# A change to a kernel

A Trainium2 kernel in raw Bass. Each change is traced through the code before it is run; then its result is given, and at the end why.

## The inputs

From the reference program:

~~~python
kernel_name = 'mk_flamingo_gated_d1_seqx_r8_a310d7'
~~~

The reference program's inputs, by name, type and shape:

~~~text
x: float32 [64, 64, 128]
ctx_1024: float32 [64, 64, 128]
g_xattn: float32 [1]
g_ffn: float32 [1]
L0_xattn_Wq: float32 [1024, 128]
L0_xattn_Wk: float32 [1024, 128]
L0_xattn_Wv: float32 [1024, 128]
L0_xattn_Wu: float32 [128, 1024]
L0_xattn_bu: float32 [128]
L0_xattn_qn_w: float32 [64]
L0_xattn_qn_b: float32 [64]
L0_xattn_kn_w: float32 [64]
L0_xattn_kn_b: float32 [64]
L0_ffn_Wg: float32 [128, 8]
L0_ffn_W1: float32 [8, 128, 512]
L0_ffn_b1: float32 [8, 512]
L0_ffn_W2: float32 [8, 512, 128]
L0_ffn_b2: float32 [8, 128]
L0_ffn_Ws1: float32 [128, 512]
L0_ffn_bs1: float32 [512]
L0_ffn_Ws2: float32 [512, 128]
L0_ffn_bs2: float32 [128]
~~~

## The kernel

This version passes the check below. Parts that the changes do not touch are left out, as marked.

~~~python
import concourse.bass as bass
from concourse import mybir
from contextlib import ExitStack
F32 = mybir.dt.float32
F32R = mybir.dt.float32r
BF16 = mybir.dt.bfloat16
I32 = mybir.dt.int32
U32 = mybir.dt.uint32
ALU = mybir.AluOpType
ACT = mybir.ActivationFunctionType
AX = mybir.AxisListType
P = 128
B, S, D = 64, 64, 128
HEADS, HD = 16, 64
INNER = HEADS * HD
TOKENS = B * S
TILES = TOKENS // P
PAIRS = HEADS // 2
E, FF = 8, 512
NX = E + 1
CH = FF // P
GT = 4
GROUPS = TILES // GT
GN = GT * P
ROW = D + 1
REGION = TOKENS + P
SPARE = 8
NT = 72
LN_EPS = 1e-5
TOPK_EPS = 1e-9
SHARED = 0.1
def flamingo_block(nc, x, ctx, g_xattn, g_ffn, wqT, wkT, wvT, wuT, bu, qn_w, qn_b, kn_w, kn_b,
# ... lines 33 to 36 left out
    with ExitStack() as stack:
        def sb(name, shape, dt=F32):
            return stack.enter_context(nc.sbuf_tensor(name, shape, dt))
        def bank(name):
            return stack.enter_context(nc.psum_tensor(name, [P, 512], F32))
        def sem(name):
            return stack.enter_context(nc.semaphore(name))
        x_res = sb("x_res", [P, TILES, D])
# ... lines 45 to 53 left out
        wide = sb("wide", [P, 4, INNER])
# ... lines 55 to 74 left out
        ident = sb("ident", [P, P])
        expo = sb("expo", [P, 2, HEADS])
        eps = sb("eps", [P, 2, HEADS])
# ... lines 78 to 84 left out
        w1_raw = sb("w1_raw", [P, NX, FF])
        w1_hi = sb("w1_hi", [P, NX, FF], F32R)
        w1_lo = sb("w1_lo", [P, NX, FF], F32R)
# ... lines 88 to 90 left out
        BC = E * (FF + D) // P
# ... lines 92 to 95 left out
        rows = late[:, 0:2 * 2 * GT * ROW].rearrange("p (u c j n) -> p u c j n", u=2, c=2, j=GT)
# ... lines 97 to 113 left out
        gT = sb("gT", [P, 2, GN], F32R)
        gT_hi, gT_lo = gT[:, 0, :], gT[:, 1, :]
        act = wide[:, 0:2, :].rearrange("p a n -> p (a n)").rearrange("p (c n) -> p c n", c=CH)
        gb6 = sb("gb6", [P, GT, 6])
        gmv = sb("gmv", [P, GT, 2])
        gve = sb("gve", [P, GT])
        grs = sb("grs", [P, GT])
        gidx = sb("gidx", [P, GT, 8], U32)
        chosen = sb("chosen", [P, 2, GT, E], BF16)
        total = sb("total", [P, E], BF16)
        run = sb("run", [P, 2, E])
# ... lines 125 to 130 left out
        tok_i = sb("tok_i", [P, 2, TILES], I32)
        before = sb("before", [P, P], BF16)
        ones_b = sb("ones_b", [P, P], BF16)
# ... lines 134 to 154 left out
        ps = [bank(f"ps{i}") for i in range(8)]
        const_in, wq_in, wu_in, ffw_in = sem("const_in"), sem("wq_in"), sem("wu_in"), sem("ffw_in")
# ... lines 157 to 167 left out
            sem(n) for n in ("s_done", "mx_ready", "sub_ready", "exp_ready", "sum_ready", "rinv_ready", "p_ready"))
        pt_done, pt0_ready, pt1_ready = sem("pt_done"), sem("pt0_ready"), sem("pt1_ready")
        o_done, o_ready, y_done, y_read, x1_ready = (sem(n) for n in ("o_done", "o_ready", "y_done", "y_read", "x1_ready"))
        f_bn, f_mv, f_ve, f_rs, f_xn, f_row = (sem(n) for n in ("f_bn", "f_mv", "f_ve", "f_rs", "f_xn", "f_row"))
        f_t, f_hi, f_lo, f_lg, f_dve, f_exp, f_ab = (sem(n) for n in ("f_t", "f_hi", "f_lo", "f_lg", "f_dve", "f_exp", "f_ab"))
        f_ab2, f_c, rows3_ready = sem("f_ab2"), sem("f_c"), sem("rows3_ready")
        f_rank, f_slot, f_sent, h_done, act_ready, fy_done, f_x2 = (
            sem(n) for n in ("f_rank", "f_slot", "f_sent", "h_done", "act_ready", "fy_done", "f_x2"))
        ffw_ready, bias_in, bias_prep, bias_ready, gp_const, pad_ready, run0 = (
            sem(n) for n in ("ffw_ready", "bias_in", "bias_prep", "bias_ready", "gp_const", "pad_ready", "run0"))
        sc_step, sched_ready, padded = sem("sc_step"), sem("sched_ready"), sem("padded")
        r_in = [sem(f"r_in{k}") for k in range(4)]
# ... lines 180 to 184 left out
        routed = nc.dram_tensor("routed", [E * REGION + SPARE * P, ROW], F32, kind="Internal").ap()
        bias1 = nc.dram_tensor("bias1", [3, E * FF], BF16, kind="Internal").ap()
        bias2 = nc.dram_tensor("bias2", [3, E * D], BF16, kind="Internal").ap()
        results = nc.dram_tensor("results", [2 * TOKENS + 2 * E * P, D], F32, kind="Internal").ap()
        block = stack.enter_context(nc.Block())
        STEADY = range(2, TILES - 2)
        def steps(eng, step):
            for s in range(-2, STEADY.start):
                step(s, s % 2, s)
            with eng.Fori(0, len(STEADY) // 2) as i:
                for half in range(2):
                    step(2 * i + (STEADY.start + half), half, STEADY.start)
            for s in range(STEADY.stop, TILES + 1):
                step(s, s % 2, s)
        def wait_apart(eng, semaphore, value, *more):
            waits = [(semaphore, value), *more]
            for _, count in waits:
                if not isinstance(count, int):
                    eng.compute_val(count)
            eng.wait_ge(ident_ready, 1)
            for which, count in waits:
                eng.wait_ge(which, count)
        def has(s):
            return 0 <= s < TILES
        def groups(eng, group):
            group(0, 0, False)
            with eng.Fori(0, GROUPS // 2 - 1) as i:
                for half in range(2):
                    group(2 * i + (1 + half), 1 - half, False)
            group(GROUPS - 1, (GROUPS - 1) % 2, True)
        ROUTED = range(4, NT - 4)
        RU = 8
        def row_steps(eng, step):
            for n in range(-2, ROUTED.start):
                step(n, n % 4, n, n + 2)
            with eng.Fori(0, len(ROUTED) // RU) as i:
                for u in range(RU):
                    step(RU * i + (ROUTED.start + u), (ROUTED.start + u) % 4, ROUTED.start, u)
            for n in range(ROUTED.stop, NT + 1):
                step(n, n % 4, n, n - ROUTED.stop)
        def tile_of_sched(what, n):
            return sched_i[0:1, what, n:n + 1] if isinstance(n, int) else sched_i[0:1, what, bass.ds(n, 1)]
        def is_row_tile(n):
            return 0 <= n < NT
        def tile_of(a, t):
            return a[:, t, :] if isinstance(t, int) else a[:, bass.ds(t, 1), :].rearrange("p a d -> p (a d)")
        @block.sync
        def _(sp):
            for c in range(4):
                n = TILES // 4
                sp.dma_start(x_res[:, c * n:(c + 1) * n, :], x_v[:, c * n:(c + 1) * n, :]).then_inc(x_in, 16)
                if c == 0:
                    for t in range(2):
                        sp.dma_start(c_in[:, t, :], ctx_v[:, t, :]).then_inc(c_loaded[t], 16)
                    for n_, w in enumerate((wqT, wkT, wvT)):
                        sp.dma_start(w_raw[:, n_, :], w).then_inc(wq_in, 16)
            sp.dma_start(wu_sb[:, :, :], wuT.rearrange("(c p) n -> p c n", p=P)).then_inc(wu_in, 16)
            sp.dma_start(wg_raw[:, :], wg).then_inc(ffw_in, 16)
            sp.dma_start(w1_raw[:, 0:E, :], w1.rearrange("e h f -> h e f")).then_inc(ffw_in, 16)
            sp.dma_start(w1_raw[:, E, :], ws1).then_inc(ffw_in, 16)
            sp.dma_start(w2_sb[:, 0:E, :, :].rearrange("p e c n -> p (e c) n"),
                         w2.rearrange("e f h -> (e f) h").rearrange("(k p) n -> p k n", p=P)).then_inc(ffw_in, 16)
            sp.dma_start(w2_sb[:, E, :, :], ws2.rearrange("(c p) n -> p c n", p=P)).then_inc(ffw_in, 16)
            sp.dma_start(bs1_sb[:, :], bs1).then_inc(ffw_in, 16)
            with sp.Fori(0, TILES // 2 - 1) as i:
                for half in range(2):
                    sp.compute_val(2 * i + (half + 2))
                    wait_apart(sp, xt_done, 2 * i + (half + 1))
                    sp.dma_start(c_in[:, half, :], ctx_v[:, bass.ds(2 * i + (half + 2), 1), :].rearrange("p a d -> p (a d)")
                                 ).then_inc(c_loaded[half], 16)
            sp.wait_ge(sched_ready, 1)
            sp.wait_ge(pad_ready, 2)
            for e in range(E):
                count = sp.value_load(cnt_i[0:1, e:e + 1], min_val=0, max_val=TOKENS)
                sp.dma_start(routed[bass.ds(count + e * REGION, P), :], pad[:, e, :]).then_inc(padded, 16)
            sp.dma_start(routed[E * REGION:E * REGION + SPARE * P, :].rearrange("(k p) n -> p k n", p=P), pad[:, E:2 * E, :]).then_inc(padded, 16)
            sp.wait_ge(padded, 16 * (E + 1))
            sp.wait_ge(f_sent, 16 * 2 * GT * GROUPS)
            def step(n, q, k, u):
                if is_row_tile(k + 2):
                    row = sp.value_load(tile_of_sched(1, n + 2), min_val=0, max_val=E * REGION + SPARE * P - P)
                    if k + 2 >= 4:
                        sp.wait_ge(r_t, n - 1)
                        sp.wait_ge(r_ix, n - 1)
                    b4 = (q + 2) % 4
                    sp.dma_start(xs_in[:, b4, :], routed[bass.ds(row, P), :]).then_inc(r_in[b4], 16)
            row_steps(sp, step)
            for k in range(4):
                sp.wait_ge(r_sent[k], 16 * (NT // 4))
            res_v = results[0:2 * TOKENS, :].rearrange("(c t p) d -> p c t d", c=2, p=P)
            for g in range(GROUPS):
                if g >= 2:
                    sp.wait_ge(o_b, GT * (g - 1))
                for c in range(2):
                    sp.dma_start(y_in[:, g % 2, c, :, :], res_v[:, c, GT * g:GT * g + GT, :]).then_inc(o_in[g % 2], 16)
            sp.wait_ge(o_stored, 16 * GROUPS)
        @block.scalar
        def _(sc):
# ... lines 283 to 291 left out
            def step(s, par, k):
                if has(k):
                    for j in range(2):
                        sc.wait_ge(qt_done, 2 * s + (j + 1))
                        nc.scalar.activation(qk_T[:, 0, 4 * j:4 * j + 4, :].rearrange("p a n -> p (a n)"), ps[6 + j][:, :],
                                             ACT.Identity, bias=lnw[:, 1:2], scale=lnw[:, 0:1]).then_inc(qT_ready, 1)
                if has(k + 1):
                    if k + 1 >= 1:
                        sc.wait_ge(ss_ready, 2 * s + 2)
                    for j in range(4):
                        sc.wait_ge(proj_done, 4 * s + (5 + j))
                        nc.scalar.activation(sq[:, j // 2, (j % 2) * 512:(j % 2) * 512 + 512], ps[j][:, :],
                                             ACT.Square, scale=HD ** -0.5).then_inc(sq_ready, 1)
                if has(k):
                    if k >= 2:
                        sc.wait_ge(o_done, 2 * s - 2)
                    for j in range(2):
                        sc.wait_ge(v_done, 2 * s + (j + 1))
                        nc.scalar.activation(v_sb[:, par, j * 512:(j + 1) * 512], ps[4 + j][:, :], ACT.Copy).then_inc(v_ready, 1)
                if has(k - 1):
                    sc.wait_ge(pt_done, 2 * s - 1)
                    nc.scalar.activation(prob_T[:, 0:4, :].rearrange("p a n -> p (a n)"), ps[6][:, :], ACT.Copy).then_inc(pt0_ready, 1)
                if has(k):
                    sc.wait_ge(sub_ready, 2 * s + 2)
                    p_all = prob[:, :, :, :].rearrange("p a b n -> p (a b n)")
                    nc.scalar.activation(p_all, p_all, ACT.Exp, scale=HD ** -0.5).then_inc(exp_ready, 1)
                if has(k - 1):
                    if k >= 2:
                        sc.wait_ge(y_done, s - 1)
                    for j in range(2):
                        sc.wait_ge(o_done, 2 * s + (j - 1))
                        nc.scalar.activation(o_T[:, :, j, :], ps[6 + j][:, :].rearrange("p (a n) -> p a n", a=PAIRS),
                                             ACT.Copy).then_inc(o_ready, 1)
                if has(k + 2):
                    sc.wait_ge(xt_done, s + 3)
                    nc.scalar.activation(xc_hi[:, par, :, :].rearrange("p a n -> p (a n)"), ps[6][:, 0:256], ACT.Copy).then_inc(xhi_ready, 1)
            steps(sc, step)
            def group(g, par, last):
                sc.wait_ge(f_t, g + 1)
                nc.scalar.activation(gT_hi, ps[6][:, :], ACT.Copy).then_inc(f_hi, 1)
                sc.wait_ge(f_dve, 15 * g + 2)
                nc.scalar.activation(gp, gp, ACT.Exp).then_inc(f_exp, 1)
                for c in range(CH):
                    sc.wait_ge(h_done, CH * g + (c + 1))
                    nc.scalar.activation(act[:, c, :], ps[c][:, :], ACT.Silu, bias=bs1_sb[:, c:c + 1]).then_inc(act_ready, 1)
            groups(sc, group)
            def row_step(n, q, k, u):
                par = q % 2
                if is_row_tile(k + 2):
                    if k >= 0:
                        sc.wait_ge(r_h, n + 1)
                    sc.wait_ge(r_t, n + 3)
                    nc.scalar.activation(xs_hi[:, par, :], ps[6 + par][:, 0:P], ACT.Copy).then_inc(r_hi, 1)
                if is_row_tile(k + 1):
                    if k + 1 >= 2:
                        sc.wait_ge(r_ta, n)
                    sc.wait_ge(r_h, n + 2)
                    nc.scalar.activation(hid[:, 1 - par, :], ps[1 - par][:, :], ACT.Silu).then_inc(r_act, 1)
                if is_row_tile(k - 1):
                    b4 = (q - 1) % 4
                    sc.wait_ge(r_y, n)
                    if k - 1 >= 4:
                        sc.wait_ge(r_sent[b4], 4 * (n - 1 - b4) if isinstance(n, int) else 4 * (n - (1 + b4)))
                    nc.scalar.activation(yb[:, b4, :], ps[4 + (1 - par)][:, 0:D], ACT.Copy).then_inc(r_yb, 1)
            row_steps(sc, row_step)
# ... lines 357 to 360 left out
        def _(gp_):
# ... lines 362 to 389 left out
            for n in range(3):
                if n > 0:
                    gp_.wait_ge(bias_prep, done)
                    nc.gpsimd.tensor_tensor(b_raw[:, :], b_raw[:, :], b_cols[:, n - 1, :], ALU.subtract).then_inc(bias_prep, 1)
                    done += 1
                    gp_.wait_ge(bias_prep, done)
# ... lines 396 to 401 left out
            for n in range(3):
                at = slice(32 * n, 32 * n + 1)
                gp_.dma_start(b1_parts[at, :, :].rearrange("p e n -> p (e n)"), bias1[n:n + 1, :]).then_inc(bias_ready, 16)
                gp_.dma_start(b2_parts[at, :, :].rearrange("p e n -> p (e n)"), bias2[n:n + 1, :]).then_inc(bias_ready, 16)
            def step(s, par, k):
                if has(k + 2):
                    gp_.wait_ge(mv_ready, s + 3)
                    nc.gpsimd.tensor_tensor(xv_eps[:, :], mv[:, 1:2], eps[:, 0, 0:1], ALU.add).then_inc(xve_ready, 1)
                    gp_.wait_ge(xve_ready, s + 3)
                    nc.gpsimd.tensor_tensor(x_rstd[:, :], xv_eps[:, :], expo[:, 0, 0:1], ALU.pow).then_inc(xrs_ready, 1)
                if has(k + 1):
                    for n in range(2):
                        gp_.wait_ge(ss_ready, 2 * s + (3 + n))
                        nc.gpsimd.tensor_tensor(var_eps[:, n, :], ss[:, n, :], eps[:, n, :], ALU.add).then_inc(ve_ready, 1)
                        gp_.wait_ge(ve_ready, 2 * s + (3 + n))
                        nc.gpsimd.tensor_tensor(rstd[:, n, :], var_eps[:, n, :], expo[:, n, :], ALU.pow).then_inc(rstd_ready, 1)
                if has(k):
                    gp_.wait_ge(rinv_ready, s + 1)
                    pv = prob[:, :, :, :].rearrange("p a b n -> p (a b) n")
                    nc.gpsimd.tensor_tensor(pv, pv, rinv[:, :].unsqueeze(2).to_broadcast([P, 2 * PAIRS, S]), ALU.mult).then_inc(p_ready, 1)
            steps(gp_, step)
            gp_.wait_ge(ffw_in, 6 * 16)
            nc.gpsimd.tensor_copy(w1_hi[:, :, :], w1_raw[:, :, :]).then_inc(ffw_ready, 1)
            nc.gpsimd.tensor_copy(wg_hi[:, :], wg_raw[:, :]).then_inc(ffw_ready, 1)
            gp_.wait_ge(ffw_ready, 2)
            nc.gpsimd.tensor_tensor(w1_lo[:, :, :], w1_raw[:, :, :], w1_hi[:, :, :].bitcast(F32), ALU.subtract).then_inc(ffw_ready, 1)
            nc.gpsimd.tensor_tensor(wg_lo[:, :], wg_raw[:, :], wg_hi[:, :].bitcast(F32), ALU.subtract).then_inc(ffw_ready, 1)
            def norm2(g):
                gp_.wait_ge(f_mv, GT * g + GT)
                nc.gpsimd.tensor_tensor(gve[:, :], gmv[:, :, 1], eps[:, 0, 0:GT], ALU.add).then_inc(f_ve, 1)
                gp_.wait_ge(f_ve, g + 1)
                nc.gpsimd.tensor_tensor(grs[:, :], gve[:, :], expo[:, 0, 0:GT], ALU.pow).then_inc(f_rs, 1)
            def group(g, par, last):
                if not last:
                    norm2(g + 1)
                wait_apart(gp_, f_slot, g + 1, (f_row, 2 * g + 2))
                for c in range(2):
                    for j in range(GT):
                        gp_.indirect_dma_start(out=routed[:, :], out_offset=bass.IndirectOffsetOnAxis(ap=slot[:, par, c, j:j + 1], axis=0),
                                               in_=rows[:, par, c, j, :], in_offset=None).then_inc(f_sent, 16)
            gp_.wait_ge(y_done, TILES)
            nc.gpsimd.memset(pad[:, :, :], 0.0).then_inc(pad_ready, 1)
            gp_.wait_ge(pad_ready, 1)
            nc.gpsimd.tensor_copy(pad[:, :, D].bitcast(I32), i32s[:, 200:200 + 2 * E]).then_inc(pad_ready, 1)
            norm2(0)
            groups(gp_, group)
            def row_step(n, q, k, u):
                if is_row_tile(k - 1):
                    b4 = (q - 1) % 4
                    wait_apart(gp_, r_yb, n)
                    gp_.indirect_dma_start(out=results[:, :], out_offset=bass.IndirectOffsetOnAxis(ap=xs_ix[:, b4:b4 + 1], axis=0),
                                           in_=yb[:, b4, :], in_offset=None).then_inc(r_sent[b4], 16)
            row_steps(gp_, row_step)
        @block.vector
        def _(ve):
            ve.wait_ge(wq_in, 48)
            for n in range(2):
                nc.vector.tensor_reduce(w_mean[:, n, :], w_raw[:, n, :].rearrange("p (h d) -> p h d", h=HEADS), AX.X, ALU.add).then_inc(wprep, 1)
            ve.wait_ge(wprep, 2)
            nc.vector.tensor_scalar(w_mean[:, :, :], w_mean[:, :, :], 1.0 / HD, None, ALU.mult).then_inc(wprep, 1)
            ve.wait_ge(wprep, 3)
            for n in range(2):
# ... lines 464 to 472 left out
            def step(s, par, k):
# ... lines 474 to 519 left out
                if has(k):
                    ve.wait_ge(exp_ready, s + 1)
                    nc.vector.tensor_reduce(sm[:, :], prob[:, :, :, :].rearrange("p a b n -> p (a b) n"), AX.X, ALU.add).then_inc(sum_ready, 1)
                    ve.wait_ge(sum_ready, s + 1)
                    if k >= 1:
                        ve.wait_ge(p_ready, s)
                    nc.vector.reciprocal(rinv[:, :], sm[:, :]).then_inc(rinv_ready, 1)
                if has(k + 2):
                    ve.wait_ge(xhi_ready, s + 3)
                    nc.vector.tensor_tensor(xc_lo[:, par, :, :].rearrange("p a n -> p (a n)"), ps[6][:, 0:256],
                                            xc_hi[:, par, :, :].rearrange("p a n -> p (a n)").bitcast(F32), ALU.subtract).then_inc(xlo_ready, 1)
                if has(k - 1):
                    ve.wait_ge(y_done, s)
                    xs = x_res[:, s - 1, :] if isinstance(s, int) else x_res[:, bass.ds(s - 1, 1), :].rearrange("p a d -> p (a d)")
                    if k >= 2:
                        ve.wait_ge(x1_ready, s - 1)
                    nc.vector.scalar_tensor_tensor(y_tmp[:, :], ps[7][:, 0:D], tg[:, 0:1], tgbu[:, :], ALU.mult, ALU.add).then_inc(y_read, 1)
                    ve.wait_ge(y_read, s)
                    nc.vector.tensor_tensor(xs, xs, y_tmp[:, :], ALU.add).then_inc(x1_ready, 1)
            ve.wait_ge(tgbu_ready, 1)
            steps(ve, step)
            ve.wait_ge(x1_ready, TILES)
            nc.vector.tensor_scalar(tg01[:, :], tg[:, 1:2], SHARED, None, ALU.mult).then_inc(run0, 1)
            nc.vector.memset(run[:, 0, :], 0.0).then_inc(run0, 1)
            nc.vector.memset(rows3[:, :], 0.0).then_inc(run0, 1)
            ve.wait_ge(run0, 3)
            for n in range(3):
                nc.vector.memset(rows3[32 * n:32 * n + 1, :], 1.0).then_inc(rows3_ready, 1)
            nc.vector.tensor_scalar(tgbs2[:, :], tgbs2[:, :], tg01[:, 0:1], None, ALU.mult).then_inc(run0, 1)
            ve.wait_ge(run0, 4)
            ve.wait_ge(gp_const, 5)
            def norm2(g, par, reused=False):
                for j in range(GT):
                    nc.vector.bn_stats(gb6[:, j, :], tile_of(x_res, GT * g + j)).then_inc(f_bn, 1)
                for j in range(GT):
                    wait_apart(ve, f_bn, GT * g + (j + 1))
                    nc.vector.bn_aggr(gmv[:, j, :], gb6[:, j, :]).then_inc(f_mv, 1)
                ve.wait_ge(f_rs, g + 1)
                if reused:
                    ve.wait_ge(f_sent, 2 * GT * 16 * (g - 1))
                for j in range(GT):
                    nc.vector.tensor_scalar(rows[:, par, 0, j, 0:D], tile_of(x_res, GT * g + j), gmv[:, j, 0:1], grs[:, j:j + 1],
                                            ALU.subtract, ALU.mult).then_inc(f_xn, 1)
            def group(g, par, last):
                ve.wait_ge(f_xn, GT * g + GT)
                nc.vector.tensor_copy(rows[:, par, 1, :, 0:D], rows[:, par, 0, :, 0:D]).then_inc(f_row, 1)
                dest = tok_i[:, :, GT * g:GT * g + GT] if isinstance(g, int) else tok_i[:, :, bass.ds(GT * g, GT)]
                nc.vector.tensor_copy(rows[:, par, :, :, D].bitcast(I32), dest).then_inc(f_row, 1)
                ve.wait_ge(f_hi, g + 1)
                nc.vector.tensor_tensor(gT_lo, ps[6][:, :], gT_hi.bitcast(F32), ALU.subtract).then_inc(f_lo, 1)
                ve.wait_ge(f_lg, g + 1)
                lg = ps[7][:, 0:GT * E].rearrange("p (j e) -> p j e", j=GT)
                nc.vector.tensor_reduce(gm, lg, AX.X, ALU.max).then_inc(f_dve, 1)
                ve.wait_ge(f_dve, 15 * g + 1)
                nc.vector.tensor_tensor(gp, lg, gm.unsqueeze(2).to_broadcast([P, GT, E]), ALU.subtract).then_inc(f_dve, 1)
                if not last:
                    norm2(g + 1, 1 - par, not (isinstance(g, int) and g == 0))
                ve.wait_ge(f_exp, g + 1)
                nc.vector.tensor_reduce(gs, gp, AX.X, ALU.add).then_inc(f_dve, 1)
                ve.wait_ge(f_dve, 15 * g + 3)
                nc.vector.reciprocal(gs, gs).then_inc(f_dve, 1)
# ... lines 581 to 586 left out
                for j in range(GT):
                    nc.vector.max_index(gidx[:, j, :], gtop[:, j, :], gp[:, j, :]).then_inc(f_ab, 1)
                nc.vector.tensor_reduce(gs, gtop[:, :, 0:2], AX.X, ALU.add).then_inc(f_dve, 1)
                ve.wait_ge(f_dve, 15 * g + 6)
                nc.vector.tensor_scalar(gs, gs, TOPK_EPS, None, ALU.add).then_inc(f_dve, 1)
                ve.wait_ge(f_dve, 15 * g + 7)
                nc.vector.reciprocal(gs, gs).then_inc(f_dve, 1)
# ... lines 594 to 598 left out
                wt = wtok[:, GT * g:GT * g + GT, :] if isinstance(g, int) else wtok[:, bass.ds(GT * g, GT), :]
                nc.vector.tensor_scalar(wt, gw, tg[:, 1:2], None, ALU.mult).then_inc(f_ab2, 1)
                for c in range(2):
                    nc.vector.tensor_tensor(oh[:, c, :, :], iot[:, :].unsqueeze(1).to_broadcast([P, GT, E]),
                                            gidf[:, :, c].unsqueeze(2).to_broadcast([P, GT, E]), ALU.is_equal).then_inc(f_ab2, 1)
                ve.wait_ge(f_ab2, 3 * g + 3)
                nc.vector.tensor_tensor(chosen[:, 0, :, :], oh[:, 0, :, :], oh[:, 1, :, :], ALU.add).then_inc(f_dve, 1)
                ve.wait_ge(f_dve, 15 * g + 11)
                nc.vector.tensor_copy(chosen[:, 1, 1, :], chosen[:, 0, 0, :]).then_inc(f_dve, 1)
                for j in range(2, GT + 1):
                    ve.wait_ge(f_dve, 15 * g + (10 + j))
                    nc.vector.tensor_tensor(chosen[:, 1, j, :] if j < GT else total[:, :], chosen[:, 1, j - 1, :], chosen[:, 0, j - 1, :],
                                            ALU.add).then_inc(f_dve, 1)
                ve.wait_ge(f_rank, g + 1)
                rk = ps[7][:, 128:128 + GT * E].rearrange("p (j e) -> p j e", j=GT)
                nc.vector.tensor_tensor(rank, rk, run[:, par, :].unsqueeze(1).to_broadcast([P, GT, E]), ALU.add).then_inc(f_c, 1)
                nc.vector.tensor_tensor(run[:, 1 - par, :], ps[7][:, 256:256 + E], run[:, par, :], ALU.add).then_inc(f_c, 1)
                ve.wait_ge(f_c, 6 * g + 2)
                nc.vector.tensor_tensor(rank, rank, ebase[:, :].unsqueeze(1).to_broadcast([P, GT, E]), ALU.add).then_inc(f_c, 1)
                ve.wait_ge(f_c, 6 * g + 3)
                for c in range(2):
                    nc.vector.tensor_tensor(hit[:, c, :, :], oh[:, c, :, :], rank, ALU.mult).then_inc(f_c, 1)
                ve.wait_ge(f_c, 6 * g + 5)
                nc.vector.tensor_reduce(slotf, hit, AX.X, ALU.add).then_inc(f_c, 1)
                ve.wait_ge(f_c, 6 * g + 6)
                nc.vector.tensor_copy(slot[:, par, :, :], slotf).then_inc(f_slot, 1)
                ve.wait_ge(fy_done, g + 1)
                xg = x_res[:, GT * g:GT * g + GT, :] if isinstance(g, int) else x_res[:, bass.ds(GT * g, GT), :]
                xg = xg.rearrange("p j d -> p (j d)")
                nc.vector.scalar_tensor_tensor(y8, ps[4][:, :], tg01[:, 0:1], xg, ALU.mult, ALU.add).then_inc(f_x2, 1)
                ve.wait_ge(f_x2, 2 * g + 1)
                nc.vector.tensor_tensor(xg.rearrange("p (j d) -> p j d", j=GT), y8.rearrange("p (j d) -> p j d", j=GT),
                                        tgbs2[:, :].unsqueeze(1).to_broadcast([P, GT, D]), ALU.add).then_inc(f_x2, 1)
            norm2(0, 0)
            groups(ve, group)
            ve.wait_ge(f_c, 6 * GROUPS)
            chain = [0]
            def link(ins):
                chain[0] += 1
                ins.then_inc(sc_step, 1)
                ve.wait_ge(sc_step, chain[0])
# ... lines 640 to 662 left out
            def row_step(n, q, k, u):
                par = q % 2
                if is_row_tile(k + 1):
                    b4 = (q + 1) % 4
                    ve.wait_ge(r_in[b4], 4 * (n + (1 - b4)) + 16)
                    if k + 1 >= 4:
                        ve.wait_ge(r_sent[b4], 4 * (n + (1 - b4)))
                    nc.vector.tensor_copy(xs_ix[:, b4:b4 + 1], xs_in[:, b4, D:ROW].bitcast(I32)).then_inc(r_ix, 1)
                if is_row_tile(k + 2):
                    ve.wait_ge(r_hi, n + 3)
                    nc.vector.tensor_tensor(xs_lo[:, par, :], ps[6 + par][:, 0:P], xs_hi[:, par, :].bitcast(F32), ALU.subtract).then_inc(r_lo, 1)
                if is_row_tile(k):
                    if k >= 2:
                        ve.wait_ge(r_y, n - 1)
                    ve.wait_ge(r_ta, n + 1)
                    nc.vector.tensor_copy(hid_T[:, par, :], ps[2 + par][:, :]).then_inc(r_aT, 1)
# ... lines 679 to 691 left out
        def _(pe):
# ... lines 693 to 695 left out
            def project(out_bank, par, src, w, cols):
                nc.tensor.matmul(out_bank, xc_hi[:, par, src, :], w_hi[:, w, cols], start=True, stop=False)
                nc.tensor.matmul(out_bank, xc_hi[:, par, src, :], w_lo[:, w, cols], start=False, stop=False)
                return nc.tensor.matmul(out_bank, xc_lo[:, par, src, :], w_hi[:, w, cols], start=False, stop=True)
            def step(s, par, k):
# ... lines 701 to 762 left out
                if has(k + 2):
# ... lines 764 to 771 left out
                    nc.tensor.transpose(ps[6][:, 0:P], xn[:, :], ident[:, :])
                    nc.tensor.transpose(ps[6][:, P:2 * P], c_in[:, par, :], ident[:, :]).then_inc(xt_done, 1)
                if has(k - 1):
                    pe.wait_ge(o_ready, 2 * s)
                    for p in range(PAIRS):
                        last = nc.tensor.matmul(ps[7][:, 0:D], o_T[:, p, :, :].rearrange("p b n -> p (b n)"), wu_sb[:, p, :],
                                                start=(p == 0), stop=(p == PAIRS - 1))
                    last.then_inc(y_done, 1)
            steps(pe, step)
            pe.wait_ge(ffw_ready, 4)
            pe.wait_ge(y_read, TILES)
            def group(g, par, last):
                pe.wait_ge(f_xn, GT * g + GT)
                for j in range(GT):
                    last_ = nc.tensor.transpose(ps[6][:, j * P:(j + 1) * P], rows[:, par, 0, j, 0:D], ident[:, :])
                last_.then_inc(f_t, 1)
                pe.wait_ge(f_lo, g + 1)
                for j in range(GT):
                    for n, (a, w) in enumerate(((gT_lo, wg_lo), (gT_lo, wg_hi), (gT_hi, wg_lo), (gT_hi, wg_hi))):
                        last_ = nc.tensor.matmul(ps[7][:, j * E:(j + 1) * E], a[:, j * P:(j + 1) * P], w[:, :], start=(n == 0), stop=(n == 3))
                last_.then_inc(f_lg, 1)
                for c in range(CH):
                    fs = slice(c * P, (c + 1) * P)
                    nc.tensor.matmul(ps[c][:, :], w1_hi[:, E, fs], gT_hi, start=True, stop=False)
                    nc.tensor.matmul(ps[c][:, :], w1_hi[:, E, fs], gT_lo, start=False, stop=False)
                    nc.tensor.matmul(ps[c][:, :], w1_lo[:, E, fs], gT_hi, start=False, stop=True).then_inc(h_done, 1)
                for c in range(CH):
                    pe.wait_ge(act_ready, CH * g + (c + 1))
                for j in range(GT):
                    for c in range(CH):
                        last_ = nc.tensor.matmul(ps[4][:, j * D:(j + 1) * D], act[:, c, j * P:(j + 1) * P], w2_sb[:, E, c, :],
                                                 start=(c == 0), stop=(c == CH - 1))
                last_.then_inc(fy_done, 1)
                pe.wait_ge(f_dve, 15 * g + 15)
                for j in range(GT):
                    out_j = ps[7][:, 128 + j * E:128 + (j + 1) * E]
                    nc.tensor.matmul(out_j, before[:, :], chosen[:, 0, j, :], start=True, stop=(j == 0))
                    if j > 0:
                        nc.tensor.matmul(out_j, ones_b[:, :], chosen[:, 1, j, :], start=False, stop=True)
                nc.tensor.matmul(ps[7][:, 256:256 + E], ones_b[:, :], total[:, :], start=True, stop=True).then_inc(f_rank, 1)
            groups(pe, group)
            pe.wait_ge(sched_ready, 1)
            pe.wait_ge(bias_ready, 96)
            pe.wait_ge(rows3_ready, 3)
            expert = {}
            def row_step(n, q, k, u):
                par = q % 2
                if is_row_tile(k + 1):
                    e_in = pe.value_load(tile_of_sched(0, n + 1), min_val=0, max_val=E - 1)
                    expert[u + 1] = e_in
                if is_row_tile(k - 1):
                    e_out = expert[u - 1] if u >= 2 else None
                    if e_out is None:
                        e_out = pe.value_load(tile_of_sched(0, n - 1), min_val=0, max_val=E - 1)
                if is_row_tile(k):
                    pe.wait_ge(r_act, n + 1)
                if is_row_tile(k + 1):
                    pe.wait_ge(r_lo, n + 2)
                    h = ps[1 - par][:, :]
                    def of(w):
                        return w[:, bass.ds(e_in, 1), :].rearrange("p a n -> p (a n)")
                    nc.tensor.matmul(h, rows3[:, :], of(b1_parts), start=True, stop=False)
                    nc.tensor.matmul(h, xs_hi[:, 1 - par, :], of(w1_hi), start=False, stop=False)
                    nc.tensor.matmul(h, xs_hi[:, 1 - par, :], of(w1_lo), start=False, stop=False)
                    nc.tensor.matmul(h, xs_lo[:, 1 - par, :], of(w1_hi), start=False, stop=True).then_inc(r_h, 1)
                if is_row_tile(k + 2):
                    b4 = (q + 2) % 4
                    pe.wait_ge(r_in[b4], 4 * (n + (2 - b4)) + 16)
                    nc.tensor.transpose(ps[6 + par][:, 0:P], xs_in[:, b4, 0:D], ident[:, :]).then_inc(r_t, 1)
                if is_row_tile(k - 1):
                    pe.wait_ge(r_aT, n)
                    if not is_row_tile(k):
                        pe.wait_ge(r_yb, n - 2)
                    y = ps[4 + (1 - par)][:, 0:D]
                    nc.tensor.matmul(y, rows3[:, :], b2_parts[:, bass.ds(e_out, 1), :].rearrange("p a n -> p (a n)"), start=True, stop=False)
                    w2e = w2_sb[:, bass.ds(e_out, 1), :, :].rearrange("p a c n -> p (a c) n")
                    for c in range(CH):
                        last_ = nc.tensor.matmul(y, hid_T[:, 1 - par, c * P:(c + 1) * P], w2e[:, c, :], start=False, stop=(c == CH - 1))
                    last_.then_inc(r_y, 1)
                if is_row_tile(k):
                    for c in range(CH):
                        last_ = nc.tensor.transpose(ps[2 + par][:, c * P:(c + 1) * P], hid[:, par, c * P:(c + 1) * P], ident[:, :])
                    last_.then_inc(r_ta, 1)
            row_steps(pe, row_step)
_INS = ['x', 'ctx_1024', 'g_xattn', 'g_ffn', 'L0_xattn_Wq', 'L0_xattn_Wk', 'L0_xattn_Wv', 'L0_xattn_Wu', 'L0_xattn_bu',
        'L0_xattn_qn_w', 'L0_xattn_qn_b', 'L0_xattn_kn_w', 'L0_xattn_kn_b', 'L0_ffn_Wg', 'L0_ffn_W1', 'L0_ffn_b1',
        'L0_ffn_W2', 'L0_ffn_b2', 'L0_ffn_Ws1', 'L0_ffn_bs1', 'L0_ffn_Ws2', 'L0_ffn_bs2']
_TRANSPOSED = ('L0_xattn_Wq', 'L0_xattn_Wk', 'L0_xattn_Wv', 'L0_xattn_Wu')
_BY_HIDDEN_UNIT = ('L0_ffn_bs1',)
def kernel(**inputs):
# ... lines 862 to 866 left out
    for name in _INS:
# ... lines 868 to 874 left out
        args.append(nc.dram_tensor(f"in_{name}", a.shape, mybir.dt.from_np(a.dtype), kind="ExternalInput").ap())
    args.append(nc.dram_tensor("out_x", [B, S, D], F32, kind="ExternalOutput").ap())
# ... lines 877 to 880 left out
~~~

## The check

Each version is built for the chip and then run in the instruction-level simulator with its race detector on. The run must end, and the outputs must be finite and agree with the reference within bounds. A version can fail by a data race, a semaphore race, a deadlock, NaN or inf, wrong values, a read of memory that it has not written, or a refusal by the build. The simulator fills memory that was never written with NaN and refuses most reads of bytes that still belong to an earlier tile. The race detector takes semaphore waits and drains, with what follows from them, as order. Queue order serves between TensorE's matmuls and transposes, except in the row-tile case below; on another engine it does not order a compute instruction's write after an earlier compute instruction's read, whatever the distance. It also counts as data races, when nothing orders them, two engines on one PSUM bank and 32-partition quadrant, reads included; two matmuls from different row tiles of one tiling mode into one bank and quadrant; and two Pool instructions in which different Q7 cores both read or both write the same 16 partitions, the cores being counted from each operand's start partition. A wait on an engine's compute instruction covers its earlier compute instructions. Most reads of SBUF or PSUM bytes last written under another tensor's name are refused, padding included.

## Change 1, to the kernel above

~~~diff
--- before.py
+++ after.py
@@ -114,10 +114,12 @@
         gT = sb("gT", [P, 2, GN], F32R)
         gT_hi, gT_lo = gT[:, 0, :], gT[:, 1, :]
         act = wide[:, 0:2, :].rearrange("p a n -> p (a n)").rearrange("p (c n) -> p c n", c=CH)
-        gb6 = sb("gb6", [P, GT, 6])
-        gmv = sb("gmv", [P, GT, 2])
-        gve = sb("gve", [P, GT])
-        grs = sb("grs", [P, GT])
+        bn6_2 = sb("bn6_2", [P, 6])
+        mv_tile = sb("mv_tile", [P, 2])
+        mv_2 = sb("mv_2", [P, TILES, 2])
+        ve_2 = sb("ve_2", [P, TILES])
+        rstd_2 = sb("rstd_2", [P, TILES])
+        normed = wide[:, 2:4, :].rearrange("p a (j n) -> p a j n", n=D)[:, :, 0:GT, :]
         gidx = sb("gidx", [P, GT, 8], U32)
         chosen = sb("chosen", [P, 2, GT, E], BF16)
         total = sb("total", [P, E], BF16)
@@ -168,11 +170,15 @@
             sem(n) for n in ("s_done", "mx_ready", "sub_ready", "exp_ready", "sum_ready", "rinv_ready", "p_ready"))
         pt_done, pt0_ready, pt1_ready = sem("pt_done"), sem("pt0_ready"), sem("pt1_ready")
         o_done, o_ready, y_done, y_read, x1_ready = (sem(n) for n in ("o_done", "o_ready", "y_done", "y_read", "x1_ready"))
-        f_bn, f_mv, f_ve, f_rs, f_xn, f_row = (sem(n) for n in ("f_bn", "f_mv", "f_ve", "f_rs", "f_xn", "f_row"))
+        agg2_done = sem("agg2_done")
+        bn2_done, mv2_ready, ve2_ready, rstd2_ready = (sem(n) for n in ("bn2_done", "mv2_ready", "ve2_ready", "rstd2_ready"))
+        f_xn, f_row = sem("f_xn"), sem("f_row")
         f_t, f_hi, f_lo, f_lg, f_dve, f_exp, f_ab = (sem(n) for n in ("f_t", "f_hi", "f_lo", "f_lg", "f_dve", "f_exp", "f_ab"))
         f_ab2, f_c, rows3_ready = sem("f_ab2"), sem("f_c"), sem("rows3_ready")
-        f_rank, f_slot, f_sent, h_done, act_ready, fy_done, f_x2 = (
-            sem(n) for n in ("f_rank", "f_slot", "f_sent", "h_done", "act_ready", "fy_done", "f_x2"))
+        f_rank, f_slot, h_done, act_ready, fy_done, f_x2 = (
+            sem(n) for n in ("f_rank", "f_slot", "h_done", "act_ready", "fy_done", "f_x2"))
+        f_sent = [sem("f_sent0"), sem("f_sent1")]
+        w1hi_ready = sem("w1hi_ready")
         ffw_ready, bias_in, bias_prep, bias_ready, gp_const, pad_ready, run0 = (
             sem(n) for n in ("ffw_ready", "bias_in", "bias_prep", "bias_ready", "gp_const", "pad_ready", "run0"))
         sc_step, sched_ready, padded = sem("sc_step"), sem("sched_ready"), sem("padded")
@@ -196,6 +202,14 @@
                     step(2 * i + (STEADY.start + half), half, STEADY.start)
             for s in range(STEADY.stop, TILES + 1):
                 step(s, s % 2, s)
+        W1_COLS = NX * FF
+        W1_SLICE = W1_COLS // len(STEADY) // 32 * 32
+        W1_STEPS = range(STEADY.start, STEADY.stop + 1)
+        w1_raw_cols, w1_hi_cols, w1_lo_cols = (w[:, :, :].rearrange("p e f -> p (e f)") for w in (w1_raw, w1_hi, w1_lo))
+        def w1_slices(s, k):
+            if k == STEADY.stop:
+                return [slice(W1_SLICE * len(STEADY), W1_COLS)]
+            return [bass.ds(W1_SLICE * s - W1_SLICE * STEADY.start, W1_SLICE)]
         def wait_apart(eng, semaphore, value, *more):
             waits = [(semaphore, value), *more]
             for _, count in waits:
@@ -207,11 +221,13 @@
         def has(s):
             return 0 <= s < TILES
         def groups(eng, group):
-            group(0, 0, False)
-            with eng.Fori(0, GROUPS // 2 - 1) as i:
+            for g in range(2):
+                group(g, g, False)
+            with eng.Fori(0, GROUPS // 2 - 2) as i:
                 for half in range(2):
-                    group(2 * i + (1 + half), 1 - half, False)
-            group(GROUPS - 1, (GROUPS - 1) % 2, True)
+                    group(2 * i + (2 + half), half, False)
+            for g in range(GROUPS - 2, GROUPS):
+                group(g, g % 2, g == GROUPS - 1)
         ROUTED = range(4, NT - 4)
         RU = 8
         def row_steps(eng, step):
@@ -228,6 +244,8 @@
             return 0 <= n < NT
         def tile_of(a, t):
             return a[:, t, :] if isinstance(t, int) else a[:, bass.ds(t, 1), :].rearrange("p a d -> p (a d)")
+        def col_of(a, t):
+            return a[:, t:t + 1] if isinstance(t, int) else a[:, bass.ds(t, 1)]
         @block.sync
         def _(sp):
             for c in range(4):
@@ -259,7 +277,8 @@
                 sp.dma_start(routed[bass.ds(count + e * REGION, P), :], pad[:, e, :]).then_inc(padded, 16)
             sp.dma_start(routed[E * REGION:E * REGION + SPARE * P, :].rearrange("(k p) n -> p k n", p=P), pad[:, E:2 * E, :]).then_inc(padded, 16)
             sp.wait_ge(padded, 16 * (E + 1))
-            sp.wait_ge(f_sent, 16 * 2 * GT * GROUPS)
+            for par in range(2):
+                sp.wait_ge(f_sent[par], 16 * GT * GROUPS)
             def step(n, q, k, u):
                 if is_row_tile(k + 2):
                     row = sp.value_load(tile_of_sched(1, n + 2), min_val=0, max_val=E * REGION + SPARE * P - P)
@@ -325,15 +344,23 @@
                 if has(k + 2):
                     sc.wait_ge(xt_done, s + 3)
                     nc.scalar.activation(xc_hi[:, par, :, :].rearrange("p a n -> p (a n)"), ps[6][:, 0:256], ACT.Copy).then_inc(xhi_ready, 1)
+                if k in W1_STEPS:
+                    sc.wait_ge(ffw_in, 6 * 16)
+                    for at in w1_slices(s, k):
+                        nc.scalar.activation(w1_hi_cols[:, at], w1_raw_cols[:, at], ACT.Copy).then_inc(w1hi_ready, 1)
             steps(sc, step)
-            def group(g, par, last):
+            def hi_part(g):
                 sc.wait_ge(f_t, g + 1)
                 nc.scalar.activation(gT_hi, ps[6][:, :], ACT.Copy).then_inc(f_hi, 1)
+            def group(g, par, last):
                 sc.wait_ge(f_dve, 15 * g + 2)
                 nc.scalar.activation(gp, gp, ACT.Exp).then_inc(f_exp, 1)
                 for c in range(CH):
                     sc.wait_ge(h_done, CH * g + (c + 1))
                     nc.scalar.activation(act[:, c, :], ps[c][:, :], ACT.Silu, bias=bs1_sb[:, c:c + 1]).then_inc(act_ready, 1)
+                if not last:
+                    hi_part(g + 1)
+            hi_part(0)
             groups(sc, group)
             def row_step(n, q, k, u):
                 par = q % 2
@@ -403,6 +430,11 @@
                 at = slice(32 * n, 32 * n + 1)
                 gp_.dma_start(b1_parts[at, :, :].rearrange("p e n -> p (e n)"), bias1[n:n + 1, :]).then_inc(bias_ready, 16)
                 gp_.dma_start(b2_parts[at, :, :].rearrange("p e n -> p (e n)"), bias2[n:n + 1, :]).then_inc(bias_ready, 16)
+            def rstd2(t):
+                gp_.wait_ge(mv2_ready, t + 1)
+                nc.gpsimd.tensor_tensor(col_of(ve_2, t), tile_of(mv_2, t)[:, 1:2], eps[:, 0, 0:1], ALU.add).then_inc(ve2_ready, 1)
+                gp_.wait_ge(ve2_ready, t + 1)
+                nc.gpsimd.tensor_tensor(col_of(rstd_2, t), col_of(ve_2, t), expo[:, 0, 0:1], ALU.pow).then_inc(rstd2_ready, 1)
             def step(s, par, k):
                 if has(k + 2):
                     gp_.wait_ge(mv_ready, s + 3)
@@ -415,35 +447,31 @@
                         nc.gpsimd.tensor_tensor(var_eps[:, n, :], ss[:, n, :], eps[:, n, :], ALU.add).then_inc(ve_ready, 1)
                         gp_.wait_ge(ve_ready, 2 * s + (3 + n))
                         nc.gpsimd.tensor_tensor(rstd[:, n, :], var_eps[:, n, :], expo[:, n, :], ALU.pow).then_inc(rstd_ready, 1)
+                if has(k - 2):
+                    rstd2(s - 2)
                 if has(k):
                     gp_.wait_ge(rinv_ready, s + 1)
                     pv = prob[:, :, :, :].rearrange("p a b n -> p (a b) n")
                     nc.gpsimd.tensor_tensor(pv, pv, rinv[:, :].unsqueeze(2).to_broadcast([P, 2 * PAIRS, S]), ALU.mult).then_inc(p_ready, 1)
+                if k in W1_STEPS:
+                    gp_.wait_ge(w1hi_ready, s - 1)
+                    for at in w1_slices(s, k):
+                        nc.gpsimd.tensor_tensor(w1_lo_cols[:, at], w1_raw_cols[:, at], w1_hi_cols[:, at].bitcast(F32), ALU.subtract).then_inc(ffw_ready, 1)
             steps(gp_, step)
-            gp_.wait_ge(ffw_in, 6 * 16)
-            nc.gpsimd.tensor_copy(w1_hi[:, :, :], w1_raw[:, :, :]).then_inc(ffw_ready, 1)
+            rstd2(TILES - 1)
             nc.gpsimd.tensor_copy(wg_hi[:, :], wg_raw[:, :]).then_inc(ffw_ready, 1)
-            gp_.wait_ge(ffw_ready, 2)
-            nc.gpsimd.tensor_tensor(w1_lo[:, :, :], w1_raw[:, :, :], w1_hi[:, :, :].bitcast(F32), ALU.subtract).then_inc(ffw_ready, 1)
+            gp_.wait_ge(ffw_ready, len(W1_STEPS) + 1)
             nc.gpsimd.tensor_tensor(wg_lo[:, :], wg_raw[:, :], wg_hi[:, :].bitcast(F32), ALU.subtract).then_inc(ffw_ready, 1)
-            def norm2(g):
-                gp_.wait_ge(f_mv, GT * g + GT)
-                nc.gpsimd.tensor_tensor(gve[:, :], gmv[:, :, 1], eps[:, 0, 0:GT], ALU.add).then_inc(f_ve, 1)
-                gp_.wait_ge(f_ve, g + 1)
-                nc.gpsimd.tensor_tensor(grs[:, :], gve[:, :], expo[:, 0, 0:GT], ALU.pow).then_inc(f_rs, 1)
             def group(g, par, last):
-                if not last:
-                    norm2(g + 1)
-                wait_apart(gp_, f_slot, g + 1, (f_row, 2 * g + 2))
+                wait_apart(gp_, f_slot, g + 1, (f_row, 3 * g + 3))
                 for c in range(2):
                     for j in range(GT):
                         gp_.indirect_dma_start(out=routed[:, :], out_offset=bass.IndirectOffsetOnAxis(ap=slot[:, par, c, j:j + 1], axis=0),
-                                               in_=rows[:, par, c, j, :], in_offset=None).then_inc(f_sent, 16)
+                                               in_=rows[:, par, c, j, :], in_offset=None).then_inc(f_sent[par], 16)
             gp_.wait_ge(y_done, TILES)
             nc.gpsimd.memset(pad[:, :, :], 0.0).then_inc(pad_ready, 1)
             gp_.wait_ge(pad_ready, 1)
             nc.gpsimd.tensor_copy(pad[:, :, D].bitcast(I32), i32s[:, 200:200 + 2 * E]).then_inc(pad_ready, 1)
-            norm2(0)
             groups(gp_, group)
             def row_step(n, q, k, u):
                 if is_row_tile(k - 1):
@@ -536,6 +564,12 @@
                     nc.vector.scalar_tensor_tensor(y_tmp[:, :], ps[7][:, 0:D], tg[:, 0:1], tgbu[:, :], ALU.mult, ALU.add).then_inc(y_read, 1)
                     ve.wait_ge(y_read, s)
                     nc.vector.tensor_tensor(xs, xs, y_tmp[:, :], ALU.add).then_inc(x1_ready, 1)
+                    wait_apart(ve, x1_ready, s, *([(mv2_ready, s - 1)] if k >= 2 else []))
+                    nc.vector.bn_stats(bn6_2[:, :], xs).then_inc(bn2_done, 1)
+                    wait_apart(ve, bn2_done, s)
+                    nc.vector.bn_aggr(mv_tile[:, :], bn6_2[:, :]).then_inc(agg2_done, 1)
+                    ve.wait_ge(agg2_done, s)
+                    nc.vector.tensor_copy(tile_of(mv_2, s - 1), mv_tile[:, :]).then_inc(mv2_ready, 1)
             ve.wait_ge(tgbu_ready, 1)
             steps(ve, step)
             ve.wait_ge(x1_ready, TILES)
@@ -548,32 +582,24 @@
             nc.vector.tensor_scalar(tgbs2[:, :], tgbs2[:, :], tg01[:, 0:1], None, ALU.mult).then_inc(run0, 1)
             ve.wait_ge(run0, 4)
             ve.wait_ge(gp_const, 5)
-            def norm2(g, par, reused=False):
+            def normalise(g, par):
+                if isinstance(g, int):
+                    ve.wait_ge(rstd2_ready, GT * g + GT)
                 for j in range(GT):
-                    nc.vector.bn_stats(gb6[:, j, :], tile_of(x_res, GT * g + j)).then_inc(f_bn, 1)
-                for j in range(GT):
-                    wait_apart(ve, f_bn, GT * g + (j + 1))
-                    nc.vector.bn_aggr(gmv[:, j, :], gb6[:, j, :]).then_inc(f_mv, 1)
-                ve.wait_ge(f_rs, g + 1)
-                if reused:
-                    ve.wait_ge(f_sent, 2 * GT * 16 * (g - 1))
-                for j in range(GT):
-                    nc.vector.tensor_scalar(rows[:, par, 0, j, 0:D], tile_of(x_res, GT * g + j), gmv[:, j, 0:1], grs[:, j:j + 1],
+                    t = GT * g + j
+                    nc.vector.tensor_scalar(normed[:, par, j, :], tile_of(x_res, t), tile_of(mv_2, t)[:, 0:1], col_of(rstd_2, t),
                                             ALU.subtract, ALU.mult).then_inc(f_xn, 1)
-            def group(g, par, last):
-                ve.wait_ge(f_xn, GT * g + GT)
-                nc.vector.tensor_copy(rows[:, par, 1, :, 0:D], rows[:, par, 0, :, 0:D]).then_inc(f_row, 1)
-                dest = tok_i[:, :, GT * g:GT * g + GT] if isinstance(g, int) else tok_i[:, :, bass.ds(GT * g, GT)]
-                nc.vector.tensor_copy(rows[:, par, :, :, D].bitcast(I32), dest).then_inc(f_row, 1)
+            def lo_part(g):
                 ve.wait_ge(f_hi, g + 1)
                 nc.vector.tensor_tensor(gT_lo, ps[6][:, :], gT_hi.bitcast(F32), ALU.subtract).then_inc(f_lo, 1)
+            def group(g, par, last):
                 ve.wait_ge(f_lg, g + 1)
                 lg = ps[7][:, 0:GT * E].rearrange("p (j e) -> p j e", j=GT)
                 nc.vector.tensor_reduce(gm, lg, AX.X, ALU.max).then_inc(f_dve, 1)
                 ve.wait_ge(f_dve, 15 * g + 1)
                 nc.vector.tensor_tensor(gp, lg, gm.unsqueeze(2).to_broadcast([P, GT, E]), ALU.subtract).then_inc(f_dve, 1)
                 if not last:
-                    norm2(g + 1, 1 - par, not (isinstance(g, int) and g == 0))
+                    normalise(g + 1, 1 - par)
                 ve.wait_ge(f_exp, g + 1)
                 nc.vector.tensor_reduce(gs, gp, AX.X, ALU.add).then_inc(f_dve, 1)
                 ve.wait_ge(f_dve, 15 * g + 3)
@@ -609,10 +635,19 @@
                     ve.wait_ge(f_dve, 15 * g + (10 + j))
                     nc.vector.tensor_tensor(chosen[:, 1, j, :] if j < GT else total[:, :], chosen[:, 1, j - 1, :], chosen[:, 0, j - 1, :],
                                             ALU.add).then_inc(f_dve, 1)
+                if not last:
+                    lo_part(g + 1)
+                ve.wait_ge(f_xn, GT * g + GT)
+                if not (isinstance(g, int) and g < 2):
+                    ve.wait_ge(f_sent[par], GT * 16 * (g - par))
+                for c in range(2):
+                    nc.vector.tensor_copy(rows[:, par, c, :, 0:D], normed[:, par, :, :]).then_inc(f_row, 1)
+                dest = tok_i[:, :, GT * g:GT * g + GT] if isinstance(g, int) else tok_i[:, :, bass.ds(GT * g, GT)]
+                nc.vector.tensor_copy(rows[:, par, :, :, D].bitcast(I32), dest).then_inc(f_row, 1)
                 ve.wait_ge(f_rank, g + 1)
-                rk = ps[7][:, 128:128 + GT * E].rearrange("p (j e) -> p j e", j=GT)
+                rk = ps[5][:, 0:GT * E].rearrange("p (j e) -> p j e", j=GT)
                 nc.vector.tensor_tensor(rank, rk, run[:, par, :].unsqueeze(1).to_broadcast([P, GT, E]), ALU.add).then_inc(f_c, 1)
-                nc.vector.tensor_tensor(run[:, 1 - par, :], ps[7][:, 256:256 + E], run[:, par, :], ALU.add).then_inc(f_c, 1)
+                nc.vector.tensor_tensor(run[:, 1 - par, :], ps[5][:, 256:256 + E], run[:, par, :], ALU.add).then_inc(f_c, 1)
                 ve.wait_ge(f_c, 6 * g + 2)
                 nc.vector.tensor_tensor(rank, rank, ebase[:, :].unsqueeze(1).to_broadcast([P, GT, E]), ALU.add).then_inc(f_c, 1)
                 ve.wait_ge(f_c, 6 * g + 3)
@@ -629,7 +664,8 @@
                 ve.wait_ge(f_x2, 2 * g + 1)
                 nc.vector.tensor_tensor(xg.rearrange("p (j d) -> p j d", j=GT), y8.rearrange("p (j d) -> p j d", j=GT),
                                         tgbs2[:, :].unsqueeze(1).to_broadcast([P, GT, D]), ALU.add).then_inc(f_x2, 1)
-            norm2(0, 0)
+            normalise(0, 0)
+            lo_part(0)
             groups(ve, group)
             ve.wait_ge(f_c, 6 * GROUPS)
             chain = [0]
@@ -778,13 +814,14 @@
                                                 start=(p == 0), stop=(p == PAIRS - 1))
                     last.then_inc(y_done, 1)
             steps(pe, step)
-            pe.wait_ge(ffw_ready, 4)
+            pe.wait_ge(ffw_ready, len(W1_STEPS) + 2)
             pe.wait_ge(y_read, TILES)
-            def group(g, par, last):
+            def transpose_tokens(g, par):
                 pe.wait_ge(f_xn, GT * g + GT)
                 for j in range(GT):
-                    last_ = nc.tensor.transpose(ps[6][:, j * P:(j + 1) * P], rows[:, par, 0, j, 0:D], ident[:, :])
+                    last_ = nc.tensor.transpose(ps[6][:, j * P:(j + 1) * P], normed[:, par, j, :], ident[:, :])
                 last_.then_inc(f_t, 1)
+            def group(g, par, last):
                 pe.wait_ge(f_lo, g + 1)
                 for j in range(GT):
                     for n, (a, w) in enumerate(((gT_lo, wg_lo), (gT_lo, wg_hi), (gT_hi, wg_lo), (gT_hi, wg_hi))):
@@ -795,6 +832,10 @@
                     nc.tensor.matmul(ps[c][:, :], w1_hi[:, E, fs], gT_hi, start=True, stop=False)
                     nc.tensor.matmul(ps[c][:, :], w1_hi[:, E, fs], gT_lo, start=False, stop=False)
                     nc.tensor.matmul(ps[c][:, :], w1_lo[:, E, fs], gT_hi, start=False, stop=True).then_inc(h_done, 1)
+                if not last:
+                    transpose_tokens(g + 1, 1 - par)
+                if not (isinstance(g, int) and g == 0):
+                    pe.wait_ge(f_x2, 2 * g - 1)
                 for c in range(CH):
                     pe.wait_ge(act_ready, CH * g + (c + 1))
                 for j in range(GT):
@@ -804,11 +845,12 @@
                 last_.then_inc(fy_done, 1)
                 pe.wait_ge(f_dve, 15 * g + 15)
                 for j in range(GT):
-                    out_j = ps[7][:, 128 + j * E:128 + (j + 1) * E]
+                    out_j = ps[5][:, j * E:(j + 1) * E]
                     nc.tensor.matmul(out_j, before[:, :], chosen[:, 0, j, :], start=True, stop=(j == 0))
                     if j > 0:
                         nc.tensor.matmul(out_j, ones_b[:, :], chosen[:, 1, j, :], start=False, stop=True)
-                nc.tensor.matmul(ps[7][:, 256:256 + E], ones_b[:, :], total[:, :], start=True, stop=True).then_inc(f_rank, 1)
+                nc.tensor.matmul(ps[5][:, 256:256 + E], ones_b[:, :], total[:, :], start=True, stop=True).then_inc(f_rank, 1)
+            transpose_tokens(0, 0)
             groups(pe, group)
             pe.wait_ge(sched_ready, 1)
             pe.wait_ge(bias_ready, 96)
~~~

### Trace

1. Hunks in order.
 - Buffers: `gb6/gmv/gve/grs` go. `bn6_2`, `mv_tile`, `mv_2` [P,32,2], `ve_2` and `rstd_2` [P,32] come, plus the view `normed` over `wide[:, 2:4, :]`.
 - Semaphores: `f_bn/f_mv/f_ve/f_rs` go; five norm semaphores and `w1hi_ready` come; `f_sent` becomes two.
 - `W1_*` and `w1_slices` are added; `groups` is peeled by two at each end; `col_of` is added.
 - SP: waits on both `f_sent`.
 - ScalarE: w1_hi slices in `step`; `hi_part` moved one group ahead.
 - Pool: `rstd2` and w1_lo slices in `step`; `norm2` goes; `f_row` target 3g+3.
 - VectorE: statistics in `step`; `normalise`; `lo_part`; row copies moved after the `chosen` chain; rank read from `ps[5]`.
 - TensorE: `ffw_ready` target; `transpose_tokens` ahead; `f_x2` wait; rank in `ps[5]`.

2. Slice arithmetic. TILES=32, STEADY=range(2,30), length 28. W1_COLS=9*512=4608; 4608//28=164, rounded to 160. Inside the loop k is always 2, so `160*s - 320` gives 0 at s=2, 2080 at s=15 and 4320 at s=29, ending at 4480. At s=30, `k == STEADY.stop` gives 4480..4608. That is 29 slices and the whole width.

3. Counts for these. `gp_.wait_ge(w1hi_ready, s - 1)` needs 1 at s=2 and 29 at s=30; ScalarE has issued exactly that many. `ffw_ready`: 29 slices plus wg_hi make 30 (`len(W1_STEPS) + 1`), wg_lo makes 31, and TensorE waits for 31. Pool lost its own `ffw_in` wait, but ScalarE's `sc.wait_ge(ffw_in, 6 * 16)` precedes each `w1hi_ready`, and six DMAs increment it. Thus w1_raw and wg_raw have arrived.

4. Can the new cross wait lock? Pool step s ends after ScalarE step s ends. ScalarE step s needs Pool's x_rstd for tile s+2 (start of Pool step s) and p_ready for tile s-1 (Pool step s-1), through TensorE. Nothing printed needs Pool step s+1. `rstd2(s-2)` waits `mv2_ready >= s-1`, made by VectorE step s-1, whose y_done depends on p_ready of tile s-2 from Pool step s-2. No cycle appears in the printed lines; parts of the VectorE and TensorE `step` are left out.

5. Statistics. At step s the tile is s-1. `wait_apart(ve, x1_ready, s, ...)` covers the add before `bn_stats`. `bn2_done >= s` covers `bn_aggr`; `agg2_done >= s` covers the copy. Is bn6_2 overwritten while read? The previous step waited `agg2_done >= s-1`. mv_tile? `mv2_ready >= s-1` for k>=2 waits for the previous copy; at s=1 there is none. Pool trips: loop t=0..27, epilogue 28..30, then `rstd2(TILES - 1)`: 32 in all. Each pow waits `ve2_ready >= t+1`.

6. The conditional wait in `normalise`: `if isinstance(g, int): ve.wait_ge(rstd2_ready, GT*g+GT)`. The calls are 0 (>=4), 1 (>=8) and 2 (>=12) with integers; 3 to 6 are symbolic and wait for nothing; 7 waits 32. Are tiles 12..27 unordered against Pool? Before those calls VectorE waits `f_lg >= 1`, and TensorE made that after `pe.wait_ge(ffw_ready, 31)`. The 31st increment is Pool's wg_lo, issued after `rstd2(31)`, and a wait on this compute instruction covers Pool's earlier compute instructions. Ordered.

7. `groups` trips: 0, 1; i in 0..1 gives 2,3,4,5; then 6, 7. Parities are 0,1,0,1,0,1,0,1, and `last` only at 7. `f_sent[par]` receives 8*16=128 per group. At g=2 the wait is 64*2=128; at g=5, par 1: 64*4=256 (groups 1, 3); at g=7: 384 (groups 1, 3, 5). Each count means every transfer of that parity so far has landed, and group g's DMAs start only after this wait, so no later increment can fill it. The Trainium skill's DMA page warns about flights sharing a semaphore; here the full sum is awaited before reuse. SP's final 16*4*8=512 is four groups.

8. Row copies: `rows[:, par, c, ...]` for c=0,1 and the index column give three `f_row` per group, matching 3g+3. `slot[:, par]` is rewritten after the same `f_sent` wait.

9. `normed` lifetime. Shape: 2 x 1024 floats split to 8 x 128, four taken; [P,2,4,128]. `act` holds `wide[:, 0:2]`, disjoint. `normalise(g+1, 1-par)` overwrites what group g-1 used. TensorE's transposes of it: VectorE already waited `f_hi >= g` in `lo_part(g-1)`, after `f_t`. VectorE's own copies (a read before a write, not ordered by its queue): group g-1 later waits `f_c 6g-4` and more on later VectorE instructions, which cover the copies. The other users of `wide` and the late views lie in left-out lines; the first write follows `x1_ready >= 32` and `rstd2_ready >= 4`, after TensorE's last attention matmul.

10. TensorE and PSUM. `ps[6]`: `transpose_tokens(g+1)` follows `f_lo >= g+1`, VectorE's read, itself after `f_hi`, ScalarE's read. gT_hi: `hi_part(g+1)` comes after ScalarE waited `h_done 4g+4`, the last matmul on gT of group g; the PSUM page says matmuls complete in program order. gT_lo: `lo_part(g+1)` waits `f_hi >= g+2`, so it too follows. `ps[4]`: `f_x2 >= 2g-1` is the `y8` read of group g-1, e.g. 1 at g=1 and 13 at g=7.

11. `ps[5]`: the rank of group g+1 waits `f_dve 15(g+1)+15`, incremented after VectorE's two reads of group g. In attention ScalarE's v copies were among its readers, finished before o_done and hence y_done. Flags: each out_j opens and closes before the next start, so a clear of the bank's bits by `start=True` harms no open sum. `ps[7]` now holds only logits; those of g+1 wait `f_lo >= g+2`, issued after the `gp` subtraction.

12. Group deadlock test at g=2. TensorE: f_lo 3, logits, h, transposes of 3 (f_xn 16, which VectorE gives right after f_lg), f_x2 3, act_ready 12, fy, f_dve 45, rank. ScalarE: exp, Silu, `hi_part(3)`. VectorE: softmax, chain to f_dve 45, `lo_part(3)` waiting f_hi 4, copies, then f_rank. The f_hi needed comes from transposes that precede both act_ready and f_dve waits on TensorE. No cycle. At g=7 the ahead parts are skipped on all three engines.

13. Operands. Pool touches only SBUF. ScalarE writes F32R from SBUF, as its F32R output from PSUM is already made in `xc_hi`. `tensor_scalar` now has pointer scalars at register offsets, `tile_of(mv_2, t)[:, 0:1]` and `col_of(rstd_2, t)`, both fp32, satisfying the shared-dtype rule on the scalar-operand page. Whether such an offset is encodable for a scalar pointer, the Trainium skill does not say; this stays a residual build risk. SBUF grows by 96 floats, 384 bytes per partition; the total cannot be formed.

14. Weighing. No count or order failed. The riskiest new access is `normalise` on loop trips reading `rstd_2` with no direct wait; it closes through `pe.wait_ge(ffw_ready, len(W1_STEPS) + 2)` and `f_lg`. Residual risks are the register-offset scalars and hidden aliases of `wide[:, 2:4]`. The forecast is that the version should pass.

Verdict before the run: it passes the check (chance of passing: 78 in 100).

### Result

The version passed the check.

## Why change 1 passed

A near version failed with a semaphore race:

~~~text
SemaphoreRace: DVE (I-2348) waits for semaphore $168 f_sent >= 16, which can be met by Pool (I-1374) (incremented it to 16) and also by Pool (I-1395) (incremented it to 128): on hardware the wait may pass after either.
~~~

From that version to this one:

~~~diff
--- before.py
+++ after.py
@@ -176,6 +176,7 @@
         f_t, f_hi, f_lo, f_lg, f_dve, f_exp, f_ab = (sem(n) for n in ("f_t", "f_hi", "f_lo", "f_lg", "f_dve", "f_exp", "f_ab"))
         f_ab2, f_c, rows3_ready = sem("f_ab2"), sem("f_c"), sem("rows3_ready")
-        f_rank, f_slot, f_sent, h_done, act_ready, fy_done, f_x2 = (
-            sem(n) for n in ("f_rank", "f_slot", "f_sent", "h_done", "act_ready", "fy_done", "f_x2"))
+        f_rank, f_slot, h_done, act_ready, fy_done, f_x2 = (
+            sem(n) for n in ("f_rank", "f_slot", "h_done", "act_ready", "fy_done", "f_x2"))
+        f_sent = [sem("f_sent0"), sem("f_sent1")]
         w1hi_ready = sem("w1hi_ready")
         ffw_ready, bias_in, bias_prep, bias_ready, gp_const, pad_ready, run0 = (
@@ -221,9 +222,11 @@
             return 0 <= s < TILES
         def groups(eng, group):
-            group(0, 0, False)
-            with eng.Fori(0, GROUPS // 2 - 1) as i:
+            for g in range(2):
+                group(g, g, False)
+            with eng.Fori(0, GROUPS // 2 - 2) as i:
                 for half in range(2):
-                    group(2 * i + (1 + half), 1 - half, False)
-            group(GROUPS - 1, (GROUPS - 1) % 2, True)
+                    group(2 * i + (2 + half), half, False)
+            for g in range(GROUPS - 2, GROUPS):
+                group(g, g % 2, g == GROUPS - 1)
         ROUTED = range(4, NT - 4)
         RU = 8
@@ -275,5 +278,6 @@
             sp.dma_start(routed[E * REGION:E * REGION + SPARE * P, :].rearrange("(k p) n -> p k n", p=P), pad[:, E:2 * E, :]).then_inc(padded, 16)
             sp.wait_ge(padded, 16 * (E + 1))
-            sp.wait_ge(f_sent, 16 * 2 * GT * GROUPS)
+            for par in range(2):
+                sp.wait_ge(f_sent[par], 16 * GT * GROUPS)
             def step(n, q, k, u):
                 if is_row_tile(k + 2):
@@ -464,5 +468,5 @@
                     for j in range(GT):
                         gp_.indirect_dma_start(out=routed[:, :], out_offset=bass.IndirectOffsetOnAxis(ap=slot[:, par, c, j:j + 1], axis=0),
-                                               in_=rows[:, par, c, j, :], in_offset=None).then_inc(f_sent, 16)
+                                               in_=rows[:, par, c, j, :], in_offset=None).then_inc(f_sent[par], 16)
             gp_.wait_ge(y_done, TILES)
             nc.gpsimd.memset(pad[:, :, :], 0.0).then_inc(pad_ready, 1)
@@ -635,6 +639,6 @@
                     lo_part(g + 1)
                 ve.wait_ge(f_xn, GT * g + GT)
-                if not (isinstance(g, int) and g == 0):
-                    ve.wait_ge(f_sent, 2 * GT * 16 * (g - 1) + 16)
+                if not (isinstance(g, int) and g < 2):
+                    ve.wait_ge(f_sent[par], GT * 16 * (g - par))
                 for c in range(2):
                     nc.vector.tensor_copy(rows[:, par, c, :, 0:D], normed[:, par, :, :]).then_inc(f_row, 1)
~~~

The place most easily broken is reuse of `rows[:, par]`, which Pool's scatters may still be reading when VectorE rewrites it. The line that keeps it right is `ve.wait_ge(f_sent[par], GT * 16 * (g - par))`.

Each group issues 2*4=8 scatters of 16, so 128. Group g first waits for 64*(g - par): 128 at g=2 and 3, 256 at 4 and 5, 384 at 6 and 7. Each target is the whole sum of the earlier groups of that parity. Group g's own scatters wait for `f_row` at 3g+3, which VectorE reaches only after this wait, so no later increment can help to meet it.

The near version kept one `f_sent` and waited for `2 * GT * 16 * (g - 1) + 16`. At g=1 that is 16, while group 0's eight scatters may all be in flight. The message says so: `f_sent >= 16` can be met by I-1374 (to 16) or I-1395 (to 128). The differing lines split the semaphore by parity, peel two groups at each end so that the skip for `g < 2` is settled at build time (`par` was already a plain integer in the near version), and wait for full sums only.

The rule comes from the message; the DMA page supports it: an intermediate value does not tell which bytes have landed, and flights sharing a semaphore mix their counts.

The trace in hindsight. The forecast was right, and step 7 decided it: targets 128, 256 and 384 are full sums per parity, awaited before that parity's next scatters.



Steps 4 and 9 rested partly on left-out lines (VectorE and TensorE `step`, other users of `wide`); step 13 left open the pointer scalars at register offsets. The pass settles these for build and simulator: no cycle, no clash over `wide[:, 2:4]` was reported, and the operands were accepted. It settles nothing about the chip.

To carry over. When a buffer's reuse is gated by a semaphore that several DMAs in flight increment, check that every increment a wait does not count is ordered after that wait or after the increments it counts; splitting the semaphore by buffer parity gives that here.
